# A change to a kernel

A Trainium2 kernel in Tile for eight cores. Each change is traced through the code before it is run; then its result is given, and at the end why.

## The inputs

From the reference program:

~~~python
kernel_name = 'mk_xattn_seq_d1_seqx_r4_71cd49'
_drawn_inputs = setup_float32
def setup_float32(seed: int=0):
    np.random.seed(seed)
    _w = jnp.asarray
    def _rec_inputs():
        import jax
        import jax.numpy as jnp
        _rk = jax.random.key(0)
        x = -0.000125 + 0.9999 * jax.random.normal(jax.random.fold_in(_rk, 1), (16, 112, 512), jnp.float32)
        _lenS = 112 - jax.random.randint(jax.random.fold_in(_rk, 7), (16,), 0, max(1, 112 // 4) + 1, jnp.int32)
        _lenS2 = 375 - jax.random.randint(jax.random.fold_in(_rk, 8), (16,), 0, max(1, 375 // 4) + 1, jnp.int32)
        _ctx_1024P = jax.random.normal(jax.random.fold_in(_rk, 11), (16, 16, 256), jnp.float32)
        _ctx_1024c = jax.random.dirichlet(jax.random.fold_in(_rk, 511), 0.3 * jnp.ones((16,), jnp.float32), (16, 375))
        _ctx_1024t = jnp.einsum('bsk,bkd->bsd', _ctx_1024c, _ctx_1024P)
        _ctx_1024t = _ctx_1024t * jax.lax.rsqrt(jnp.mean(jnp.square(_ctx_1024t)) + 1e-12) * 0.953939
        ctx_1024 = 4.13588e-05 + 0.999923 * (_ctx_1024t + 0.3 * jax.random.normal(jax.random.fold_in(_rk, 611), (16, 375, 256), jnp.float32))
        return (x, ctx_1024)
    x, ctx_1024 = _rec_inputs()
    def _L0_xattn_setup():
        import jax, jax.numpy as jnp
        import numpy as np
        EPS = 1e-06
        def _rmsnorm(x, w):
            var = jnp.mean(jnp.square(x), axis=-1, keepdims=True)
            return x * jax.lax.rsqrt(var + EPS) * w
        key = jax.random.key(0)
        ks = jax.random.split(key, 6)
        B, N, M = (4, 1024, 512)
        d_model, memory_dim = (512, 256)
        hidden_states = jax.random.normal(ks[0], (B, N, d_model), dtype=jnp.float32)
        memory = jax.random.normal(ks[1], (B, M, memory_dim), dtype=jnp.float32)
        W_mem = jax.random.normal(ks[2], (d_model, memory_dim), dtype=jnp.float32) / np.sqrt(memory_dim)
        W_gate = jax.random.normal(ks[3], (d_model, 2 * d_model), dtype=jnp.float32) / np.sqrt(2 * d_model)
        b_gate = jax.random.normal(ks[4], (d_model,), dtype=jnp.float32) * 0.01
        norm_w = jnp.ones((d_model,), dtype=jnp.float32)
        return {'hidden_states': hidden_states, 'memory': memory, 'W_mem': W_mem, 'W_gate': W_gate, 'b_gate': b_gate, 'norm_w': norm_w}
    _L0_xattn_all = _L0_xattn_setup()
    _L0_xattn_in = {k: v for k, v in _L0_xattn_all.items() if k in ('W_mem', 'W_gate', 'b_gate', 'norm_w')}
    del _L0_xattn_all
    return {'x': x, 'ctx_1024': ctx_1024, 'L0_xattn_W_mem': _L0_xattn_in['W_mem'], 'L0_xattn_W_gate': _L0_xattn_in['W_gate'], 'L0_xattn_b_gate': _L0_xattn_in['b_gate'], 'L0_xattn_norm_w': _L0_xattn_in['norm_w']}
def setup_float32(seed=0):
    import zlib
    import numpy as np
    out = dict(_drawn_inputs(seed))
    spreads = {'L0_xattn_norm_w': (1.0, 0.2)}
    factors = {'L0_xattn_b_gate': 50.776}
    for name, (base, spread) in spreads.items():
        noise = np.random.default_rng([zlib.crc32(name.encode()), seed]).standard_normal(out[name].shape)
        drawn = base * np.exp(spread * noise) if base else spread * noise
        out[name] = jnp.asarray(drawn.astype(out[name].dtype))
    for name, factor in factors.items():
        out[name] = (out[name] * factor).astype(out[name].dtype)
    return out
def setup_inputs():
    return {k: jnp.asarray(v).astype(jnp.bfloat16) for k, v in setup_float32(0).items()}
~~~

## The kernel

This version passes the check below.

~~~python
from concourse import mybir
from concourse.libnrt import (
    CoreAddress,
    get_dma_mask_from_physical,
    logical_to_physical_core_id,
)
AF = mybir.ActivationFunctionType
ALU = mybir.AluOpType
AX = mybir.AxisListType
BF = mybir.dt.bfloat16
F32 = mybir.dt.float32
I32 = mybir.dt.int32
SP = mybir.EngineType.SP
POOL = mybir.EngineType.Pool
PE = mybir.EngineType.PE
ACT = mybir.EngineType.Activation
DVE = mybir.EngineType.DVE
NB = 2
N = 112
D = 512
E = 256
M = 375
MP = 125
MT = 3
EPS = 1e-6
FS = D // 8
def input_shard_spec():
    axes = ("core_a", "core_b", "hbm")
    return {
        "x": (axes, None, None),
        "ctx_1024": (axes, None, None),
        "L0_xattn_W_gate": (axes, None),
    }
def kernel(tc, ins, outs):
    nc = tc.nc
    x, mem = ins["x"], ins["ctx_1024"]
    w, wg = ins["L0_xattn_W_mem"], ins["L0_xattn_W_gate"]
    bg, nw = ins["L0_xattn_b_gate"], ins["L0_xattn_norm_w"]
    out = outs[0]
    groups = [list(range(8))]
    with tc.sbuf_pool(name="sb", bufs=1) as sb, tc.psum_pool(name="ps", bufs=1) as ps:
        xn = [sb.tile([N, D], BF, name=f"xn{b}") for b in range(NB)]
        wn = [sb.tile([128, 2, E], BF, name=f"wn{i}") for i in range(2)]
        mn = [sb.tile([MP, MT, E], BF, name=f"mn{b}") for b in range(NB)]
        wgs = sb.tile([FS, 2 * D], BF, name="wgs")
        bgb = sb.tile([N, D], BF, name="bgb")
        nwb = sb.tile([N, D], BF, name="nwb")
        ident = sb.tile([128, 128], BF, name="ident")
        zer = sb.tile([128, D], BF, name="zer")
        epst = sb.tile([128, 1], F32, name="epst")
        mhalf = sb.tile([N, 1], F32, name="mhalf")
        junk = sb.tile([128, 1], F32, name="junk")
        nc.vector.memset(zer[:], 0.0)
        mv = mem.rearrange("b (p t) e -> p b t e", t=MT)
        wv = w.rearrange("(k p) e -> p k e", p=128)
        nc.sync.dma_start(out=xn[0][:], in_=x[0])
        nc.sync.dma_start(out=mn[0][:], in_=mv[:, 0])
        nc.sync.dma_start(out=wn[0][:], in_=wv[:, 0:2])
        nc.sync.dma_start(out=wn[1][:], in_=wv[:, 2:4])
        nc.sync.dma_start(out=wgs[:], in_=wg[:, :])
        nc.sync.dma_start(
            out=bgb[:], in_=bg.rearrange("(o f) -> o f", o=1).broadcast_to([N, D])
        )
        nc.sync.dma_start(out=xn[1][:], in_=x[1])
        nc.sync.dma_start(out=mn[1][:], in_=mv[:, 1])
        nc.sync.dma_start(
            out=nwb[:], in_=nw.rearrange("(o f) -> o f", o=1).broadcast_to([N, D])
        )
        nc.gpsimd.memset(ident[:], 1.0)
        nc.gpsimd.affine_select(
            out=ident[:], in_=ident[:], pattern=[[-1, 128]],
            compare_op=ALU.is_equal, fill=0.0, base=0, channel_multiplier=1,
        )
        nc.vector.memset(epst[:], EPS)
        nc.gpsimd.memset(mhalf[:], -0.5)
        recv = sb.tile([N, 7, NB, D], BF, name="recv")
        mine = [sb.tile([N, D], BF, name=f"mine{b}") for b in range(NB)]
        xT = [sb.tile([128, 4, N], BF, name=f"xT{b}") for b in range(NB)]
        qT = [sb.tile([128, 2, N], BF, name=f"qT{b}") for b in range(NB)]
        mT = [sb.tile([128, 2, M], BF, name=f"mT{b}") for b in range(NB)]
        wT = sb.tile([128, 2, D], BF, name="wT")
        w2T = sb.tile([128, 4, FS], BF, name="w2T")
        part1 = [sb.tile([128, 2, FS], BF, name=f"part1{i}") for i in range(2)]
        partg = sb.tile([128, 2, FS], BF, name="partg")
        full1 = [sb.tile([128, 8, 2, FS], BF, name=f"full1{i}") for i in range(2)]
        fullg = sb.tile([128, 8, 2, FS], BF, name="fullg")
        PT = [sb.tile([MP, MT, N], BF, name=f"PT{b}") for b in range(NB)]
        PTl = sb.tile([MP, N], BF, name="PTl")
        cT = [sb.tile([128, 2, N], BF, name=f"cT{b}") for b in range(NB)]
        def tp():
            return ps.tile([128, 1024], BF, name="tp", tag="tp", bufs=3)
        def mm(shape, name):
            return ps.tile(shape, F32, name=name, tag="mm", bufs=2)
        H = D // 2
        halves = (slice(0, H), slice(H, D))
        g0 = [ps.tile([N, D], F32, name=f"gt0{h}") for h in range(2)]
        g1 = ps.tile([N, D], F32, name="gt1")
        gt = (
            ((halves[0], g0[0][:, 0:H]), (halves[1], g0[1][:, 0:H])),
            ((halves[0], g1[:, 0:H]), (halves[1], g0[0][:, 0:H])),
        )
        def warm(b, n=D):
            nc.tensor.matmul(
                (g0[0], g1, g0[1])[b][:, 0:n], lhsT=zer[:, 0:N], rhs=zer[:, 0:n], start=True, stop=False,
                skip_group_check=True,
            )
        def x_tr(b):
            pt = tp()
            for k in range(4):
                nc.tensor.transpose(
                    pt[:, k * N : (k + 1) * N], xn[b][:, k * 128 : (k + 1) * 128],
                    ident[0:N, 0:N],
                )
            src = pt[:, 0 : 4 * N].rearrange("p (k n) -> p k n", k=4)
            if b == 0:
                for ks in (slice(0, 2), slice(2, 4)):
                    nc.vector.tensor_copy(out=xT[b][:, ks], in_=src[:, ks])
            else:
                nc.vector.tensor_copy(out=xT[b][:], in_=src)
        def q_mm(b):
            qp = (
                mm([128, 2, N], "qp") if b == 0
                else ps.tile([128, 2, N], F32, name="qq", tag="tp", bufs=3)
            )
            for i in range(2):
                for et in range(2):
                    for j in range(2):
                        k = 2 * i + j
                        nc.tensor.matmul(
                            qp[:, et, :], lhsT=wn[i][:, j, et * 128 : (et + 1) * 128],
                            rhs=xT[b][:, k], start=(k == 0 and et == 0),
                            stop=(k == 3 and et == 1), skip_group_check=True,
                        )
            if b == 0:
                nc.vector.tensor_scalar_mul(qT[b][:], qp[:], float(D) ** -0.5)
            else:
                nc.scalar.mul(qT[b][:], qp[:], float(D) ** -0.5)
        def m_tr(b):
            for ets in ((0,), (1,)) if b == 0 else ((0, 1),):
                pt = tp()
                for et in ets:
                    for t in range(MT):
                        nc.tensor.transpose(
                            pt[:, et * 384 + t * 128 : et * 384 + t * 128 + MP],
                            mn[b][:, t, et * 128 : (et + 1) * 128], ident[0:MP, 0:MP],
                        )
                lo, hi = ets[0], ets[-1] + 1
                dst = mT[b][:, lo:hi].rearrange("p e (t m) -> p e t m", t=MT)
                src = pt[:, 0:768].rearrange("p (e t m) -> p e t m", e=2, t=MT)
                yield lambda: nc.vector.tensor_copy(
                    out=dst, in_=src[:, lo:hi, :, 0:MP]
                )
        def w_tr(et):
            pt = tp()
            for k in range(4):
                nc.tensor.transpose(
                    pt[:, k * 128 : (k + 1) * 128],
                    wn[k // 2][:, k % 2, et * 128 : (et + 1) * 128], ident[:],
                )
            return lambda: nc.scalar.mul(wT[:, et, :], pt[:, 0:D], 0.5)
        def wg_tr():
            pt = tp()
            for c in range(8):
                nc.tensor.transpose(
                    pt[:, c * FS : (c + 1) * FS], wgs[:, c * 128 : (c + 1) * 128],
                    ident[0:FS, 0:FS],
                )
            src = pt[:, 0 : 8 * FS].rearrange("p (c f) -> p c f", c=8)
            for i in range(2):
                nc.scalar.copy(part1[i][:], src[:, 2 * i : 2 * i + 2])
            nc.scalar.copy(w2T[:], src[:, 4:8])
        def g_mm():
            gp = mm([128, 2, FS], "gp")
            for et in range(2):
                for k in range(4):
                    nc.tensor.matmul(
                        gp[:, et, :], lhsT=wn[k // 2][:, k % 2, et * 128 : (et + 1) * 128],
                        rhs=w2T[:, k, :], start=(k == 0), stop=(k == 3),
                    )
            nc.scalar.copy(partg[:], gp[:])
        sps, dgs, Ps = {}, {}, {}
        def s_mm(b):
            sps[b] = mm([N, M], "sp")
            for et in range(2):
                nc.tensor.matmul(
                    sps[b][:], lhsT=qT[b][:, et, :], rhs=mT[b][:, et, :],
                    start=(et == 0), stop=(et == 1),
                )
        nmx = [sb.tile([N, 1], F32, name=f"nmx{b}") for b in range(NB)]
        rs = [sb.tile([N, 1], F32, name=f"rs{b}") for b in range(NB)]
        ssum = [sb.tile([N, 1], F32, name=f"ssum{b}") for b in range(NB)]
        def smax(b):
            nc.vector.reduce_max(nmx[b][:], sps[b][:], axis=AX.X, negate=True)
        def sexp(b):
            Ps[b] = sb.tile([N, M], BF, name=f"P{b}")
            nc.scalar.activation(
                Ps[b][:], sps[b][:], AF.Exp, bias=nmx[b][:], scale=1.0,
                accum_out=ssum[b][:],
            )
        def sdiag(b):
            nc.vector.reciprocal(rs[b][:], ssum[b][:])
            dgs[b] = sb.tile([N, N], BF, name=f"dg{b}")
            nc.vector.tensor_scalar_mul(dgs[b][:], ident[0:N, 0:N], rs[b][:])
        def pt_of(b, t):
            return PTl[:] if (b, t) == (0, 2) else PT[b][:, t, :]
        def p_tr(b):
            pp = mm([MP, MT, N], "pp")
            last = ps.tile([MP, N], F32, name="pl", tag="tp", bufs=3) if b == 0 else None
            for t in range(MT):
                nc.tensor.matmul(
                    last[:] if (b, t) == (0, 2) else pp[:, t, :],
                    lhsT=Ps[b][:, t * MP : (t + 1) * MP], rhs=dgs[b][:],
                    start=True, stop=True,
                )
            if b == 0:
                nc.vector.tensor_copy(out=PT[b][:, 0:2], in_=pp[:, 0:2])
                nc.scalar.copy(PTl[:], last[:])
            else:
                nc.scalar.copy(PT[b][:], pp[:])
        def c_mm(b):
            for et in range(2):
                cp = (
                    mm([128, N], "cp") if et == 0
                    else ps.tile([128, N], F32, name="cq", tag="tp", bufs=3)
                )
                for t in range(MT):
                    nc.tensor.matmul(
                        cp[:], lhsT=mn[b][:, t, et * 128 : (et + 1) * 128],
                        rhs=pt_of(b, t), start=(t == 0), stop=(t == MT - 1),
                    )
                nc.scalar.copy(cT[b][:, et, :], cp[:])
        def bias(b, i=0):
            c, g = gt[b][i]
            if b != i:
                nc.vector.tensor_copy(out=g, in_=bgb[:, c])
            else:
                nc.scalar.copy(g, bgb[:, c])
        def gx_mm(b, ks=range(4), sel=(0, 1)):
            for k in ks:
                for c, g in (gt[b][i] for i in sel):
                    nc.tensor.matmul(
                        g, lhsT=xT[b][:, k, :],
                        rhs=full1[k // 2][:, c.start // FS : c.stop // FS, k % 2, :],
                        start=False, stop=False, skip_group_check=True,
                    )
        cxs = ([], [])
        def gate_mm(b, i):
            c, g = gt[b][i]
            for et in range(2):
                nc.tensor.matmul(
                    g, lhsT=cT[b][:, et, :],
                    rhs=fullg[:, c.start // FS : c.stop // FS, et, :],
                    start=False, stop=(et == 1), skip_group_check=True,
                )
        def cx_mm(b, i):
            cx = ps.tile([N, D], F32, name=f"cx{b}", tag="tp", bufs=3)[:, 0:H]
            cxs[b].append(cx)
            for et in range(2):
                nc.tensor.matmul(
                    cx, lhsT=cT[b][:, et, :], rhs=wT[:, et, halves[i]],
                    start=(et == 0), stop=(et == 1),
                )
        th = [sb.tile([N, D], BF, name=f"th{b}") for b in range(NB)]
        gc = [sb.tile([N, D], BF, name=f"gc{b}") for b in range(NB)]
        fu = [sb.tile([N, D], BF, name=f"fu{b}") for b in range(NB)]
        fw = [sb.tile([N, D], BF, name=f"fw{b}") for b in range(NB)]
        sq = [sb.tile([N, D], BF, name=f"sq{b}") for b in range(NB)]
        def tanh(b, i):
            nc.scalar.activation(th[b][:, halves[i]], gt[b][i][1], AF.Tanh, scale=0.5)
        def mix(b, i):
            h = halves[i]
            nc.vector.scalar_tensor_tensor(
                gc[b][:, h], th[b][:, h], 1.0, cxs[b][i], op0=ALU.add, op1=ALU.mult
            )
        def addx(b, i):
            h = halves[i]
            nc.vector.tensor_add(fu[b][:, h], gc[b][:, h], xn[b][:, h])
        ms = sb.tile([N, 1], F32, name="ms")
        rr0 = sb.tile([N, 1], F32, name="rr0")
        def norm_pool():
            nc.vector.tensor_tensor_reduce(
                sq[0][:], fu[0][:], fu[0][:], 1.0 / D, EPS, ALU.mult, ALU.add, ms[:],
            )
            nc.gpsimd.tensor_tensor(rr0[:], ms[:], mhalf[:], op=ALU.pow)
            nc.vector.tensor_mul(fw[0][:], fu[0][:], nwb[:])
        def last0():
            nc.vector.tensor_scalar_mul(mine[0][:], fw[0][:], rr0[:])
        def norm_act(b):
            ss = [sb.tile([N, 1], F32, name=f"ss{b}{i}") for i in range(2)]
            nc.scalar.activation(
                sq[b][:, halves[0]], fu[b][:, halves[0]], AF.Square,
                scale=float(D) ** -0.5, accum_out=ss[0][:],
            )
            nc.vector.tensor_tensor_reduce(
                sq[b][:, halves[1]], fu[b][:, halves[1]], fu[b][:, halves[1]],
                1.0 / D, EPS, ALU.mult, ALU.add, ss[1][:],
            )
            nc.vector.tensor_mul(fw[b][:], fu[b][:], nwb[:])
            rr = sb.tile([N, 1], F32, name=f"rr{b}")
            nc.scalar.activation(
                rr[:], ss[1][:], AF.Abs_reciprocal_sqrt, scale=1.0, bias=ss[0][:]
            )
            nc.vector.tensor_scalar_mul(mine[b][:], fw[b][:], rr[:])
        with tc.manual_schedule(engines={PE, ACT, DVE}):
            nc.scalar.activation(junk[:], epst[:], AF.Exp)
            for i in range(4):
                warm(i % 3)
            x_tr(0)
            warm(0, 256)
            for ev in m_tr(0):
                ev()
            q_mm(0)
            bias(0, 0)
            bias(0, 1)
            wg_tr()
            s_mm(0)
            smax(0)
            w_tr(0)()
            x_tr(1)
            (ev_m1,) = m_tr(1)
            sexp(0)
            ev_m1()
            g_mm()
            pieces = ((full1[0], part1[0]), (full1[1], part1[1]), (fullg, partg))
            with tc.collective(
                replica_groups=groups, shared_outs=[p[0][:] for p in pieces], sems=3
            ) as cg:
                for i, (dst, src) in enumerate(pieces):
                    cg.remote_dma_broadcast_einops(
                        dst[:].rearrange("p r c f -> p r (c f)"),
                        src[:].rearrange("p c f -> p (c f)"),
                        remote_sem=cg.sems[i], repeat="R p f -> S p R f",
                    )
                for i, (dst, src) in enumerate(pieces):
                    cg.wait_inc(cg.sems[i], 16, acquire=[dst[:]])
            q_mm(1)
            gx_mm(0, (0,))
            sdiag(0)
            ev_w1 = w_tr(1)
            p_tr(0)
            ev_w1()
            s_mm(1)
            smax(1)
            gx_mm(0, (1,))
            c_mm(0)
            bias(1, 0)
            sexp(1)
            gx_mm(0, (2, 3))
            gate_mm(0, 0)
            cx_mm(0, 0)
            gate_mm(0, 1)
            cx_mm(0, 1)
            tanh(0, 0)
            tanh(0, 1)
            sdiag(1)
            bias(1, 1)
            p_tr(1)
            gx_mm(1, sel=(0,))
            gx_mm(1, (0,), sel=(1,))
            c_mm(1)
            gx_mm(1, (1, 2, 3), sel=(1,))
            for i in range(2):
                gate_mm(1, i)
                cx_mm(1, i)
            for i in range(2):
                mix(0, i)
            for i in range(2):
                addx(0, i)
            for i in range(2):
                tanh(1, i)
            nc.scalar.activation(junk[:], epst[:], AF.Abs_reciprocal_sqrt)
            norm_pool()
            last0()
            for i in range(2):
                mix(1, i)
            for i in range(2):
                addx(1, i)
            norm_act(1)
        parts = (
            (range(1, 2), range(2, 5, 2), range(5, 7), range(3, 4), range(7, 8)),
            (range(1, 2), range(2, 5, 2), range(5, 7), range(3, 4), range(7, 8)),
        )
        base = (0, len(parts[0]))
        with tc.collective(
            replica_groups=groups, shared_outs=[recv[:]], sems=sum(map(len, parts))
        ) as cc:
            ov = out.rearrange("(r b) n d -> n r b d", b=NB)
            for arm in tc.SwitchCoreId([POOL, SP], n=128):
                rank = arm.logical % 8
                root = arm.logical - rank
                rp = logical_to_physical_core_id(root)
                addr = CoreAddress.from_physical(rp)
                def mask_of(r):
                    return get_dma_mask_from_physical(
                        logical_to_physical_core_id(root + r), rp
                    )
                if rank == 0:
                    cc.wait_entry_barrier(synchronizes=[recv[:]])
                    nc.sync.dma_start(out=ov[:, 0, 0], in_=mine[0][:])
                    for b in range(NB):
                        for g, part in enumerate(parts[b]):
                            rows = slice(part.start, part.stop, part.step)
                            slots = slice(part.start - 1, part.stop - 1, part.step)
                            if b == 0 and 7 in part:
                                nc.sync.dma_start(out=ov[:, 0, 1], in_=mine[1][:])
                            inc = sum(mask_of(r).bit_count() for r in part)
                            cc.wait_inc(
                                cc.sems[base[b] + g], inc,
                                acquire=[recv[:, slots, b, :]],
                            )
                            nc.sync.dma_start(
                                out=ov[:, rows, b], in_=recv[:, slots, b, :]
                            )
                else:
                    for b in range(NB):
                        g = [rank in part for part in parts[b]].index(True)
                        cc.remote_dma(
                            recv[:, rank - 1, b, :], mine[b][:],
                            remote_sem=cc.sems[base[b] + g],
                            pid=addr.pnc, routing_id=addr.rid,
                            dma_engine_mask=mask_of(rank),
                        )
~~~

## The check

Each version is built for the chip and then run in the instruction-level simulator with its race detector on. The run must end, and the outputs must be finite and agree with the reference within bounds. A version can fail by a data race, a semaphore race, a deadlock, NaN or inf, wrong values, a read of memory that it has not written, or a refusal by the build. The simulator fills memory that was never written with NaN and refuses most reads of bytes that still belong to an earlier tile. Tile gives a tile its slot at its first write; tiles of one tag take their slots in the order in which the code first writes them, while other ready work may be reordered; a deadlock over slots is found when the kernel is built. The race detector takes semaphore waits and drains, with what follows from them, as order. Queue order serves between TensorE's matmuls and transposes, except in the row-tile case below; on another engine it does not order a compute instruction's write after an earlier compute instruction's read, whatever the distance. It also counts as data races, when nothing orders them, two engines on one PSUM bank and 32-partition quadrant, reads included; two matmuls from different row tiles of one tiling mode into one bank and quadrant; and two Pool instructions in which different Q7 cores both read or both write the same 16 partitions, the cores being counted from each operand's start partition. A wait on an engine's compute instruction covers its earlier compute instructions. Most reads of SBUF or PSUM bytes last written under another tensor's name are refused, padding included.

## Change 1, to the kernel above

~~~diff
--- before.py
+++ after.py
@@ -63,9 +63,9 @@
         )
         nc.sync.dma_start(out=xn[1][:], in_=x[1])
         nc.sync.dma_start(out=mn[1][:], in_=mv[:, 1])
-        nc.sync.dma_start(
-            out=nwb[:], in_=nw.rearrange("(o f) -> o f", o=1).broadcast_to([N, D])
-        )
+        nwv = nw.rearrange("(o f) -> o f", o=1).broadcast_to([N, D])
+        for lo, hi in ((0, 40), (40, 80), (80, N)):
+            nc.sync.dma_start(out=nwb[lo:hi], in_=nwv[lo:hi])
         nc.gpsimd.memset(ident[:], 1.0)
         nc.gpsimd.affine_select(
             out=ident[:], in_=ident[:], pattern=[[-1, 128]],
@@ -97,7 +97,7 @@
         g1 = ps.tile([N, D], F32, name="gt1")
         gt = (
             ((halves[0], g0[0][:, 0:H]), (halves[1], g0[1][:, 0:H])),
-            ((halves[0], g1[:, 0:H]), (halves[1], g0[0][:, 0:H])),
+            ((halves[0], g1[:, 0:H]), (halves[1], g0[0][:, H:D])),
         )
         def warm(b, n=D):
             nc.tensor.matmul(
@@ -231,10 +231,12 @@
                 nc.scalar.copy(cT[b][:, et, :], cp[:])
         def bias(b, i=0):
             c, g = gt[b][i]
-            if b != i:
+            if b == i == 0:
+                nc.vector.tensor_copy(out=g0[0][:], in_=bgb[:])
+            elif b == 0:
+                nc.scalar.copy(g, bgb[:, c])
+            else:
                 nc.vector.tensor_copy(out=g, in_=bgb[:, c])
-            else:
-                nc.scalar.copy(g, bgb[:, c])
         def gx_mm(b, ks=range(4), sel=(0, 1)):
             for k in ks:
                 for c, g in (gt[b][i] for i in sel):
@@ -276,12 +278,22 @@
             h = halves[i]
             nc.vector.tensor_add(fu[b][:, h], gc[b][:, h], xn[b][:, h])
         ms = sb.tile([N, 1], F32, name="ms")
+        junkw = sb.tile([N, H], BF, name="junkw")
         rr0 = sb.tile([N, 1], F32, name="rr0")
+        ss00 = sb.tile([N, 1], F32, name="ss00")
+        def square0():
+            nc.scalar.activation(
+                junkw[:], fu[0][:, 0:H], AF.Square,
+                scale=float(D) ** -0.5, accum_out=ss00[:],
+            )
         def norm_pool():
             nc.vector.tensor_tensor_reduce(
-                sq[0][:], fu[0][:], fu[0][:], 1.0 / D, EPS, ALU.mult, ALU.add, ms[:],
-            )
-            nc.gpsimd.tensor_tensor(rr0[:], ms[:], mhalf[:], op=ALU.pow)
+                sq[0][:, halves[1]], fu[0][:, halves[1]], fu[0][:, halves[1]],
+                1.0 / D, EPS, ALU.mult, ALU.add, ms[:],
+            )
+            nc.gpsimd.scalar_tensor_tensor(
+                rr0[:], ms[:], ss00[:], mhalf[:], op0=ALU.add, op1=ALU.pow
+            )
             nc.vector.tensor_mul(fw[0][:], fu[0][:], nwb[:])
         def last0():
             nc.vector.tensor_scalar_mul(mine[0][:], fw[0][:], rr0[:])
@@ -347,25 +359,26 @@
             sexp(1)
             gx_mm(0, (2, 3))
             gate_mm(0, 0)
+            gate_mm(0, 1)
             cx_mm(0, 0)
-            gate_mm(0, 1)
             cx_mm(0, 1)
             tanh(0, 0)
             tanh(0, 1)
             sdiag(1)
-            bias(1, 1)
             p_tr(1)
+            mix(0, 0)
+            mix(0, 1)
+            addx(0, 0)
+            square0()
+            addx(0, 1)
             gx_mm(1, sel=(0,))
             gx_mm(1, (0,), sel=(1,))
             c_mm(1)
             gx_mm(1, (1, 2, 3), sel=(1,))
             for i in range(2):
                 gate_mm(1, i)
+            for i in range(2):
                 cx_mm(1, i)
-            for i in range(2):
-                mix(0, i)
-            for i in range(2):
-                addx(0, i)
             for i in range(2):
                 tanh(1, i)
             nc.scalar.activation(junk[:], epst[:], AF.Abs_reciprocal_sqrt)
~~~

### Trace

**Step 1. The diff by hunk.**
- Load of `nwb`: one DMA becomes three, rows 0:40, 40:80, 80:112.
- `gt[1][1]`: moves from `g0[0][:, 0:H]` to `g0[0][:, H:D]`, columns 256:512 of the bank of `g0[0]`.
- `bias`: (0,0) now writes all 512 columns of `g0[0]` on VectorE; (0,1) goes to ScalarE; b = 1 goes to VectorE.
- `norm_pool`: new `junkw`, `ss00` and `square0`; the VectorE sum covers half 1 only; Pool gets a `scalar_tensor_tensor`.
- Schedule: `gate_mm(0,1)` moves ahead of `cx_mm(0,0)`; `bias(1,1)` is removed; mix/addx of b = 0 move ahead of `gx_mm(1)`; both `gate_mm(1,i)` precede both `cx_mm(1,i)`.

**Step 2. The three loads of `nwb`.** 40 + 40 + 32 = 112 rows, without gap or overlap. Source and destination slices agree. The reader `tensor_mul(fw[0][:], fu[0][:], nwb[:])` touches all three, and Tile gives it waits on each writer. Closed.

**Step 3. Who supplies the bias of b = 1, half 1?** With `bias(1,1)` gone, the data must come from `nc.vector.tensor_copy(out=g0[0][:], in_=bgb[:])`. Columns 256:512 receive `bgb[:, 256:512]`, and c of `gt[1][1]` is `halves[1]`, so the columns match. As data, the right values sit in the bank. `gt[0][0]` uses columns 0:256 only, so nothing of b = 0 overwrites them.

**Step 4. Do the matmuls add to that data?** `gx_mm` uses `start=False`, so the outcome depends on the written-bits. The Trainium skill's PSUM page states that a matmul with the first flag clears the bits of the whole 2 KiB bank on the quadrants it writes, sets bits only on its own output columns, and that VectorE and ScalarE writes change no bit. The history of the bank of `g0[0]`, a [112, 512] fp32 tile that fills one bank, is as follows.
- `warm(i % 3)` for i = 0, 1, 2, 3 goes to `g0[0]`, `g1`, `g0[1]`, `g0[0]`, each with n = 512 and `start=True`. After i = 3 all 512 columns of `g0[0]` have their bits set.
- `warm(0, 256)` follows `x_tr(0)`, also with `start=True`, output `[:, 0:256]`. It clears all 512 columns' bits in quadrants 0 to 3 (112 partitions round up to 128), then sets columns 0:256. Columns 256:512 are now clear.
- `bias(0,0)` writes the data on VectorE; the bits stay set in 0:256 and clear in 256:512.
- `gx_mm(0, ...)` and `gate_mm(0,0)` write columns 0:256 with `start=False`; they add, correctly, and touch no bit at 256:512.
- `gx_mm(1, (0,), sel=(1,))` with k = 0 writes columns 256:512 with `start=False`. The bits are clear, so it overwrites, and the preloaded bias is lost. It sets the bits.
- k = 1, 2, 3 and `gate_mm(1,1)`, et = 0, 1, add onto that result.

**Step 5. Could any other matmul set those bits between?** Writers of `g0[0]` are `warm`, the `gt[0][0]` path and the `gt[1][1]` path. After `warm(0, 256)` there is no further `warm` call. PE is in `manual_schedule(engines={PE, ACT, DVE})`, and the queue runs matmuls in program order, so `warm(0, 256)` stays the last clearing matmul. In the version before, `gt[1][1]` lay in columns 0:256, whose bits were set, so its bias was kept. The loss is new and holds on every schedule.

**Step 6. How large is the error?** The missing term is `b_gate[256:512]`, drawn with spread 0.01 and then scaled by 50.776, about 0.5. `tanh(1,1)` reads the pre-activation without it; a shift of 0.5 moves the sigmoid by up to about 0.12. This multiplies the context, is added to x and normalised. The error falls on columns 256:512 of every odd batch, a quarter of the output, at hundredths to a tenth against outputs near 1. The bound is not printed; a systematic error of this size exceeds bf16 rounding.

**Step 7. The other accumulators.** `g0[1][:, 0:H]` and `g1[:, 0:H]` were last started by full-width warms, so columns 0:256 have set bits, and their biases from `bias(0,1)` and `bias(1,0)` are kept.

**Step 8. Is there a bank conflict on `g0[0]`?** `tanh(0,0)` reads columns 0:256 on ScalarE while `gx_mm(1, (0,), sel=(1,))` writes 256:512 in the same bank. Tile orders same-bank accesses of one tensor from two engines, and the tanh precedes in program order. The write waits for it, so no conflict opens.

**Step 9. The new norm of b = 0.** `ss00` = sum over half 0 of fu²/D; `ms` = EPS + the sum over half 1 of fu²/D. Pool computes (`ms` + `ss00`)^(-0.5). All operands are [112, 1] fp32 in SBUF, written before the read by `square0`, the reduce and the memset of `mhalf`. Pow already runs on Pool in `before.py`; whether the builder takes this fused form there is not stated by the skill, and no printed line refuses it. `junkw` adds 512 bytes per partition.

**Step 10. Slots and engine order.** In tag `tp` the order is cx(0,0), cx(0,1), cq(1), cx(1,0), cx(1,1), with 3 slots. cx(1,0) reuses the slot of cx(0,0), released by `mix(0,0)`, which needs only `tanh(0,0)` and that cx. ScalarE runs tanh(0,0), tanh(0,1), the PT copy, `square0`, then the cT copies; `square0` waits on `addx(0,0)` on VectorE, which waits on earlier tanhs only. VectorE's `sdiag(1)` needs `sexp(1)`, earlier on ScalarE. No cycle appears.

**Step 11. Weighing.** The build, the ordering and the slots show no failure. The dropped bias is certain: the 256-column warm left the bits of columns 256:512 clear, and a VectorE preload cannot set them. All values stay finite. The forecast is a finished run with wrong values; the residual doubt is whether the bound admits the error.

Verdict before the run: it gives wrong values (chance of passing: 8 in 100).

### Result

The version was refused by the build.

~~~text
ValueError: I-377: Engine Pool is invalid for TensorScalarPtr instruction. Must be DVE. A scalar_tensor_tensor runs only on the Vector engine (DVE), and the compiler refuses the program. Use nc.vector.scalar_tensor_tensor
~~~

## Trying a fix

The message refuses a `TensorScalarPtr` instruction on engine Pool. The only `scalar_tensor_tensor` on Pool is the one the change put in `norm_pool`, in place of a `tensor_tensor` power; `mix` already runs its own on VectorE. The repair must form (`ms` + `ss00`) to the power `mhalf` in a legal form. Two Pool `tensor_tensor` calls, add then pow, keep that work on Pool, and the kernel's power already had this form.

The refusal hid the fault of steps 4 and 5: `warm(0, 256)` clears the written-bits of all 512 columns of `g0[0]` and sets 0:256 only, so k = 0 of `gx_mm(1, (0,), sel=(1,))` overwrites the bias in 256:512. Warming all 512 columns sets those bits and keeps the single wide preload.

~~~diff
--- before.py
+++ after.py
@@ -292,7 +292,6 @@
                 1.0 / D, EPS, ALU.mult, ALU.add, ms[:],
             )
-            nc.gpsimd.scalar_tensor_tensor(
-                rr0[:], ms[:], ss00[:], mhalf[:], op0=ALU.add, op1=ALU.pow
-            )
+            nc.gpsimd.tensor_tensor(rr0[:], ms[:], ss00[:], op=ALU.add)
+            nc.gpsimd.tensor_tensor(rr0[:], rr0[:], mhalf[:], op=ALU.pow)
             nc.vector.tensor_mul(fw[0][:], fu[0][:], nwb[:])
         def last0():
@@ -319,5 +318,5 @@
                 warm(i % 3)
             x_tr(0)
-            warm(0, 256)
+            warm(0)
             for ev in m_tr(0):
                 ev()
~~~

Both Pool calls use the `tensor_tensor` form that built before, and all operands start at partition 0, so each Q7 core keeps its own partitions. The in-place power reads `rr0` after the add through a dependency that Tile tracks. The full warm precedes `bias(0, 0)` and leaves 512 set bits, so both halves accumulate. No tile or slot is added. The residual risk is another fault behind the refusal, such as an unseen ordering of the shared bank. Chance of passing: 88 in 100.

The patched version passed the check.

The run confirms that the build takes the two Pool `tensor_tensor` calls and that the patched version passes; it was not run on a chip. The patch cures the refusal and gives up only the fused form and the narrow warm. The add could also stand on VectorE. No run tested `warm(0)` alone, so the bias fault rests on the trace's account of the written-bits.

## Why change 1 failed

The deciding rule comes from the message: a `scalar_tensor_tensor`, which the build names a `TensorScalarPtr` instruction, runs only on the Vector engine, and the change issued one on Pool. Before the change this norm put on Pool, apart from the memset of `mhalf`, only `nc.gpsimd.tensor_tensor(rr0[:], ms[:], mhalf[:], op=ALU.pow)`, another instruction form, which the build accepts.

On a chip. The build refuses this version, so no program exists and nothing reaches a chip.

The trace in hindsight. Step 9 had the faulty line in hand and let it through. It noted that pow already runs on Pool, left open whether the builder takes the fused form, and went on because "no printed line refuses it". The printed code showed that the form was new on Pool: the passing line is a `tensor_tensor`, and the kernel's other `scalar_tensor_tensor`, in `mix`, is issued on `nc.vector`. That call alone does not settle the rule, since it reads `cxs[b][i]` in PSUM, which Pool cannot access. Step 11's "The build, the ordering and the slots show no failure" rested on that.

Steps 3 to 5 reasoned soundly about the bits after `warm(0, 256)`, and the patched version does not have that fault, because its last warm of `g0[0]` sets the bits of all 512 columns. The wrong values forecast for the failing version were never run: a refusal by the build comes before any value.

Step 10's "which waits on earlier tanhs only" was too narrow: the `mix` calls ahead of `addx(0, 0)` on VectorE also wait for the `cx_mm(0, ...)` matmuls. Those are earlier in the schedule, so this did not affect the verdict.

Step 6's "The error falls on columns 256:512" was also too narrow: the norm scales each row by a sum over all 512 columns, so columns 0:256 of the odd batches would shift as well, though less.

To carry over. When a change fuses Pool instructions into one, check that the instruction form itself is allowed on Pool; an ALU operation accepted there in `tensor_tensor` does not make `scalar_tensor_tensor` legal.
